# A change to a kernel

A Trainium2 kernel in raw Bass. Each change is traced through the code before it is run; then its result is given, and at the end why.

## The inputs

From the reference program:

~~~python
kernel_name = 'mk_flamingo_gated_d2_seqx_r8_1b5a06'
~~~

The reference program's inputs, by name, type and shape:

~~~text
x: float32 [8, 128, 512]
ctx_4096: float32 [8, 128, 512]
itok_BxS2_0_2047: int32 [8, 128]
g_xattn: float32 [2]
g_ffn: float32 [2]
L0_ffn_gate: float32 [8, 16]
L0_ffn_kernel: float32 [512, 512]
L0_ffn_bias: float32 [512]
L0_ffn_lora_A: float32 [16, 32, 512]
L0_ffn_lora_B: float32 [16, 512, 32]
L0_ffn_lora_A_shared: float32 [32, 512]
L0_ffn_lora_B_shared: float32 [512, 32]
L1_xattn_Wq: float32 [512, 512]
L1_xattn_Wk: float32 [512, 128]
L1_xattn_Wv: float32 [512, 128]
L1_xattn_Wo: float32 [512, 512]
L1_ffn_W_base: float32 [512, 512]
L1_ffn_b_base: float32 [512]
L1_ffn_W_gate: float32 [8, 512]
L1_ffn_W_thr: float32 [1, 512]
L1_ffn_b_thr: float32 [1]
L1_ffn_A: float32 [8, 16, 512]
L1_ffn_B: float32 [8, 512, 16]
~~~

## The kernel

This version passes the check below. Parts that the changes do not touch are left out, as marked.

~~~python
from contextlib import ExitStack
import concourse.bass as bass
import numpy as np
from concourse import mybir
ALU = mybir.AluOpType
ACT = mybir.ActivationFunctionType
AX = mybir.AxisListType
F32 = mybir.dt.float32
F32R = mybir.dt.float32r
I32 = mybir.dt.int32
P = 128
B = 8
D = 512
KC = D // P
SLOTS = 4
GROUPS = B // SLOTS
NL, R0 = 16, 32
H, G, DH = 32, 8, 16
REP = H // G
E, R1 = 8, 16
ER = E * R1
HGW = ER + E + 2
EPS = 1e-5
ROPE_THETA = 10000.0
BANKS = 8
class PsumRing:
    def __init__(self, setup, loop):
        self.place, self.before, self.count = {}, {}, [0] * BANKS
        self.end_of_setup = self.assign(setup, False)
        before = list(self.count)
        self.end_of_loop = self.assign(loop, True)
        self.per = [a - b for a, b in zip(self.count, before)]
# ... lines 33 to 48 left out
    def bank(self, name):
        return self.place[name][0]
    def nth(self, name, it):
        b, n, in_loop = self.place[name]
        return it * self.per[b] + n if in_loop else n
def setup_uses():
    u = [("GREP",)] + [("AEFF", c) for c in range(KC)] + [("LBT", c) for c in range(KC)]
    u += [("BEFF", h) for h in range(GROUPS)]
    u += [("AST",), ("BST",)] + [("AGT", c) for c in range(KC)] + [("MBT",)] + [("WBT", c) for c in range(KC)]
    return u
def loop_uses():
    u = [("CT", s) for s in range(SLOTS)]
    for s in range(SLOTS + 1):
        if s < SLOTS:
            u.append(("XT0", s))
        if s:
            u.append(("SIM", s - 1))
    u += [("CTX0", 0), ("CTX0", 1), ("KV", 0), ("CTX0", 2), ("CTX0", 3), ("KV", 1), ("XT1", 0), ("XT1", 1), ("KV", 2),
          ("AX", 0), ("FFN0", 0), ("XT1", 2), ("FFN0", 1), ("XT1", 3), ("KV", 3), ("AX", 1), ("FFN0", 2), ("XT2", 0),
          ("FFN0", 3), ("XT2", 1), ("Q", 0)]
    for s in range(SLOTS + 1):
        if s >= 2:
            u += [("UT", s - 2, 0), ("UT", s - 2, 1)]
        if s < SLOTS:
            u += [("KT", s)] + ([("Q", 1)] if s == 0 else []) + [("QN", s)]
        if s >= 2:
            u.append(("CNT", s - 2))
        if s == SLOTS:
            u.append(("XT3", 0))
        if s:
            u.append(("MT", s - 1))
        if s < SLOTS:
            u += [("QT", s, gp) for gp in range(G // 2)]
        if s >= 2:
            u.append(("WO", s - 2))
        if 0 < s < SLOTS - 1:
            u.append(("Q", s + 1))
        if s == SLOTS:
            u += [("HG", 0), ("BASE", 0), ("XT3", 1)]
        for g in range(G):
            if s:
                u.append(("S2", s - 1, g))
            if s < SLOTS:
                u.append(("S1", s, g))
            if s and g == 5:
                u.append(("PV", s - 1, 0))
        if s + 2 < SLOTS:
            u.append(("XT2", s + 2))
        if s:
            u.append(("PV", s - 1, 1))
    u += [("HG", 1), ("BASE", 1), ("UT", 3, 0), ("UT", 3, 1), ("XT3", 2), ("CNT", 3), ("HG", 2), ("BASE", 2),
          ("WO", 3), ("HWT", 0), ("HWT", 1), ("FREE", 0), ("FREE", 1), ("XT3", 3), ("HG", 3), ("BASE", 3), ("HWT", 2),
          ("HWT", 3), ("FREE", 2), ("FREE", 3)]
    return u
HT_ORDER = ([("XT1", 0), ("XT1", 1), ("XT1", 2), ("XT1", 3), ("XT2", 0), ("XT2", 1), ("XT2", 2), ("XT2", 3)]
            + [("CNT", 0), ("CNT", 1), ("CNT", 2), ("XT3", 0), ("XT3", 1), ("XT3", 2), ("CNT", 3), ("XT3", 3)])
HT_SIDE = {("XT1", 0): 0, ("XT1", 1): 1, ("XT1", 2): 0, ("XT1", 3): 1, ("XT2", 0): 0, ("XT2", 1): 1, ("XT2", 2): 1,
# ... lines 106 to 108 left out
GATE_STEPS = 11
def build(nc, x, ctx, pos, g_xattn, g_ffn, gate, w0, bias0, lora_a, lora_b, lora_as, lora_bs,
          wq, wk, wv, wo, w_base, b_base, w_gate, w_thr, b_thr, moe_a, moe_b, out):
    ring = PsumRing(setup_uses(), loop_uses())
    with ExitStack() as stack:
        def sb(name, shape, dt=F32):
            return stack.enter_context(nc.sbuf_tensor(name, [P] + shape, dt))
        def sem(name):
            return stack.enter_context(nc.semaphore(name))
# ... lines 118 to 120 left out
        mask_g = sb("mask_g", [2])
# ... lines 122 to 149 left out
        X = sb("X", [SLOTS, D])
        XB = sb("XB", [SLOTS, D])
        C = sb("C", [SLOTS, D])
        V1 = sb("V1", [SLOTS, G, 32])
        KO = sb("KO", [SLOTS, G * DH])
        XN = sb("XN", [2, D])
        HT = sb("HT", [2, KC, 2, P], F32R)
        KT1 = sb("KT1", [2, 2, G * DH])
        KS = sb("KS", [G // 2, 2, 2, 32])
        QN = sb("QN", [2, REP * P], F32R)
        sel_q = sb("sel_q", [G // 2, 6, 32], F32R)
        PR = sb("PR", [SLOTS, P])
        QT = sb("QT", [2, G // 2, REP * P], F32R)
        KBD = sb("KBD", [2, G // 2, 2, P], F32R)
        NM = sb("NM", [REP, G])
        NMHL = sb("NMHL", [REP, 2 * G])
        MT = sb("MT", [REP * P], F32R)
        PT = sb("PT", [G, REP * P])
        CU = sb("CU", [2, REP * P])
        RS = sb("RS", [2, REP, REP])
        AXT = sb("AXT", [2, 2, P], F32R)
        HWT = sb("HWT", [2, 2, P], F32R)
# ... lines 172 to 182 left out
        QO = XB[:, 1]
# ... lines 184 to 194 left out
        psum = [stack.enter_context(nc.psum_tensor(f"bank{n}", [P, 512], F32)) for n in range(BANKS)]
# ... lines 196 to 213 left out
        ct_ready, xt0_ready, max0_ready, exp0_done, sum0_inv, p0_ready = (
            sem(n) for n in ("ct_ready", "xt0_ready", "max0_ready", "exp0_done", "sum0_inv", "p0_ready"))
# ... lines 216 to 227 left out
        def filled_at(name, it=0):
            return filled[ring.bank(name)], ring.nth(name, it) + 1
        def drained(name, it=0):
# ... lines 231 to 266 left out
        def pair_n(p, it):
            return it * (SLOTS // 2) + (p + 1)
        def ln_n(layer, s, it):
            return it * 4 * SLOTS + (layer * SLOTS + s + 1)
        def ht_n(name, it):
            return it * len(HT_ORDER) + (HT_ORDER.index(name) + 1)
        def xb3_n(s, it):
            return it * SLOTS + (XB3_ORDER.index(s) + 1)
        def slot_n(s, it):
            return it * SLOTS + (s + 1)
# ... lines 277 to 309 left out
            def store_group(it):
                for s in range(SLOTS):
                    sp.wait_ge(resid_done, ln_n(3, s, it))
                    sp.dma_start(out[it * SLOTS + s], XB[:, s]).then_inc(out_stored[s], 16)
# ... lines 314 to 359 left out
            def ln_scale(layer, s, it):
                pool.wait_ge(ln_var, ln_n(layer, s, it))
                pool.tensor_tensor(ve[:, s % 2], mv[:, s % 2, 1:2], eps_t[:], ALU.add).then_inc(ln_eps, 1)
                pool.wait_ge(ln_eps, ln_n(layer, s, it))
                pool.tensor_tensor(rstd[:, s % 2], ve[:, s % 2], half_neg[:], ALU.pow).then_inc(ln_rstd, 1)
# ... lines 365 to 372 left out
            def rotate(dst, a, b, done):
                pool.tensor_tensor(dst[0], a[0], b[1], ALU.add).then_inc(done, 1)
                pool.tensor_tensor(dst[1], a[1], b[0], ALU.add).then_inc(done, 1)
            def k_add(s, it):
                pool.wait_ge(k_prod, 2 * slot_n(s, it))
                a, b = (KT1[:, s % 2, j].rearrange("p (g h d) -> p h g d", g=G, h=2) for j in range(2))
                o = KO[:, s].rearrange("p (g h d) -> p h g d", g=G, h=2)
                rotate([o[:, 0], o[:, 1]], [a[:, 0], a[:, 1]], [b[:, 0], b[:, 1]], ko_ready)
            def k_lo(s, it):
                pool.wait_ge(ks_hi, slot_n(s, it))
                pool.tensor_tensor(KS[:, :, :, 1], KO[:, s].rearrange("p (g n) -> p g n", n=32).unsqueeze(2)
                                   .to_broadcast([P, G // 2, 2, 32]), KS[:, :, :, 0], ALU.subtract).then_inc(ks_lo, 1)
            def q_add(s, it):
                pool.wait_ge(q_prod, 2 * slot_n(s, it))
                if s:
                    pool.wait_ge(*filled_at(("QN", s - 1), it))
                a, b = (qr[:, j].rearrange("p (g r h d) -> p h g r d", g=G, r=REP, h=2) for j in range(2))
                o = QO.rearrange("p (r g h d) -> p h g r d", g=G, r=REP, h=2)
                rotate([o[:, 0], o[:, 1]], [a[:, 0], a[:, 1]], [b[:, 0], b[:, 1]], qo_ready)
# ... lines 392 to 427 left out
        def _(act):
# ... lines 429 to 439 left out
            def copy(out_ap, in_ap):
                return act.activation(out_ap, in_ap, ACT.Copy)
# ... lines 442 to 468 left out
            def hi_of_transposed(name, it):
                act.wait_ge(*filled_at(name, it))
                copy(HT[:, 0, :, HT_SIDE[name]], psum[ring.bank(name)][:].rearrange("p (c t) -> p c t", c=KC)
                     ).then_inc(ht_hi, 1)
            def exp0(s, it):
                act.wait_ge(max0_ready, slot_n(s, it))
                act.activation(PR[:, s], psum[ring.bank(("SIM", s))][:, 0:P], ACT.Exp, bias=smx[:, s, 0:1],
                               accum_out=smx[:, s, 1:2]).then_inc(exp0_done, 1)
            def xt0_copy(s, it):
                act.wait_ge(*filled_at(("XT0", s), it))
                act.activation(xt0[:, s % 2], psum[ring.bank(("XT0", s))][:].rearrange("p (c t) -> p c t", c=KC),
                               ACT.Copy, scale=P ** -0.5).then_inc(xt0_ready, 1)
            def a_cat_hi(p, it):
                if p:
                    act.wait_ge(*filled_at(("AX", p - 1), it))
                copy(a_cat[:, 0, :, 0::2], a_eff[:, :, bass.ds(it * SLOTS + 2 * p, 2)]).then_inc(acat_hi, 1)
            def b_cat_hi(p, it):
                act.wait_ge(braw_ready, 2 * pair_n(p, it))
                copy(b_cat[:, 0], b_raw[:]).then_inc(bcat_hi, 1)
            def keys_hi(s, it):
                act.wait_ge(ko_ready, 2 * slot_n(s, it))
                if s:
                    act.wait_ge(*filled_at(("KT", s - 1), it))
                copy(KS[:, :, :, 0].bitcast(F32R), KO[:, s].rearrange("p (g n) -> p g n", n=32).unsqueeze(2)
                     .to_broadcast([P, G // 2, 2, 32])).then_inc(ks_hi, 1)
            def value_heads(s, it):
                act.wait_ge(k_prod, 2 * slot_n(s, it))
                copy(V1[:, s, :, 0:DH], psum[ring.bank(("KV", s))][:, P:2 * P].rearrange("p (g d) -> p g d", g=G)
                     ).then_inc(v_ready, 1)
            def axt_hi_part(p, it):
                act.wait_ge(*filled_at(("AX", p), it))
                copy(AXT[:, 0], psum[ring.bank(("AX", p))][:, 0:2 * P].rearrange("p (s t) -> p s t", s=2)
                     ).then_inc(axt_hi, 1)
            def experts_to_sbuf(s, it):
                act.wait_ge(*filled_at(("HG", s), it))
                copy(hgs[s // 2][:, s % 2], psum[ring.bank(("HG", s))][:, 0:HGW]).then_inc(hg_ready, 1)
            def gate_exponentials(p, it):
                act.wait_ge(gate_args, 2 * pair_n(p, it))
                act.activation(gt[:, 2 * p:2 * p + 2], gt[:, 2 * p:2 * p + 2], ACT.Exp).then_inc(gate_exp, 1)
            def hi_of_experts(s, it):
                act.wait_ge(*filled_at(("HWT", s), it))
                copy(HWT[:, s % 2, 0], psum[ring.bank(("HWT", s))][:, 0:P]).then_inc(hwt_hi, 1)
            with act.Fori(0, GROUPS, 1) as it:
                a_cat_hi(0, it)
                for s in range(SLOTS):
                    act.wait_ge(*filled_at(("CT", s), it))
                    copy(ct[:, s], psum[ring.bank(("CT", s))][:].rearrange("p (c t) -> p c t", c=KC)).then_inc(
                        ct_ready, 1)
                xt0_copy(0, it)
                for s in range(1, SLOTS):
                    xt0_copy(s, it)
                    exp0(s - 1, it)
                exp0(SLOTS - 1, it)
                b_cat_hi(0, it)
                value_heads(0, it)
                value_heads(1, it)
                keys_hi(0, it)
                hi_of_transposed(("XT1", 0), it)
                hi_of_transposed(("XT1", 1), it)
                value_heads(2, it)
                axt_hi_part(0, it)
                a_cat_hi(1, it)
                hi_of_transposed(("XT1", 2), it)
                hi_of_transposed(("XT1", 3), it)
                b_cat_hi(1, it)
                value_heads(3, it)
                axt_hi_part(1, it)
                hi_of_transposed(("XT2", 0), it)
                hi_of_transposed(("XT2", 1), it)
                for s in range(SLOTS + 1):
                    if s < SLOTS:
                        act.wait_ge(*filled_at(("KT", s), it))
                        for g2 in range(2):
                            act.activation(KBD[:, s % 2, :, g2], psum[ring.bank(("KT", s))][:].rearrange(
                                "p (g t) -> p g t", g=G // 2), ACT.Copy, scale=mask_g[:, g2:g2 + 1]).then_inc(
                                kbd_ready, 1)
                        act.wait_ge(*filled_at(("QN", s), it))
                        copy(QN[:, 0], psum[ring.bank(("QN", s))][:]).then_inc(qn_hi, 1)
                    if s >= 2:
                        hi_of_transposed(("CNT", s - 2), it)
                    if s == SLOTS:
                        hi_of_transposed(("XT3", 0), it)
                    if s:
                        act.wait_ge(*filled_at(("MT", s - 1), it))
                        copy(MT[0:2 * G], psum[ring.bank(("MT", s - 1))][0:2 * G]).then_inc(mt_ready, 1)
                    if s < SLOTS:
                        for gp in range(2):
                            act.wait_ge(*filled_at(("QT", s, gp), it))
                            copy(QT[:, s % 2, gp], psum[ring.bank(("QT", s, gp))][:]).then_inc(qt_by_act, 1)
                    if s + 1 < SLOTS:
                        keys_hi(s + 1, it)
# ... lines 560 to 566 left out
                                exp1_done, 1)
                    if s + 2 < SLOTS:
                        hi_of_transposed(("XT2", s + 2), it)
                    if s:
                        act.wait_ge(*filled_at(("PV", s - 1, 0), it))
                        copy(CU[:, 0], psum[ring.bank(("PV", s - 1, 0))][:]).then_inc(cu_by_act, 1)
                experts_to_sbuf(1, it)
                hi_of_transposed(("XT3", 2), it)
                hi_of_transposed(("CNT", 3), it)
                gate_exponentials(0, it)
# ... lines 577 to 585 left out
        def _(dve):
            def recip(out_ap, in_ap):
                return dve.reciprocal(out_ap, in_ap)
# ... lines 589 to 593 left out
            def rope(ins):
                step[0] += 1
                ins.then_inc(rope_step, 1)
                dve.wait_ge(rope_step, step[0])
# ... lines 598 to 626 left out
            def minus_hi(lo_ap, whole, hi_ap):
                return dve.tensor_tensor(lo_ap, whole, hi_ap.bitcast(F32), ALU.subtract)
# ... lines 629 to 662 left out
            def ln_moments(layer, s, it):
                if layer == 0:
                    dve.wait_ge(x_in[s], 16 * (it + 1))
                else:
                    dve.wait_ge(resid_done, ln_n(layer - 1, s, it))
                dve.bn_stats(stats[:, s % 2], X[:, s]).then_inc(ln_stats, 1)
                dve.wait_ge(ln_stats, ln_n(layer, s, it))
                dve.memset(wait_spot[:], 0.0)
                dve.bn_aggr(mv[:, s % 2], stats[:, s % 2]).then_inc(ln_var, 1)
            def ln_normalize(layer, s, it):
                dve.wait_ge(ln_rstd, ln_n(layer, s, it))
                if s >= 2:
                    dve.wait_ge(*filled_at((f"XT{layer}", s - 2), it))
                elif layer:
                    dve.wait_ge(*filled_at((f"XT{layer - 1}", s + 2), it))
                dve.tensor_scalar(XN[:, s % 2], X[:, s], mv[:, s % 2, 0:1], rstd[:, s % 2], ALU.subtract,
                                  ALU.mult).then_inc(xn_ready, 1)
            def lo_of_transposed(name, it):
                dve.wait_ge(ht_hi, ht_n(name, it))
                side = HT_SIDE[name]
                minus_hi(HT[:, 1, :, side], psum[ring.bank(name)][:].rearrange("p (c t) -> p c t", c=KC),
                         HT[:, 0, :, side]).then_inc(ht_lo, 1)
            def residual(layer, s, it):
                name = (("CTX0", "FFN0", "WO", "BASE")[layer], s)
                dve.wait_ge(*filled_at(name, it))
                y = psum[ring.bank(name)][:]
                if layer == 0:
                    dve.tensor_tensor(X[:, s], y, X[:, s], ALU.add).then_inc(resid_done, 1)
                elif layer == 2:
                    dve.scalar_tensor_tensor(out=X[:, s], in0=y, scalar=tg[:, 1:2], in1=X[:, s], op0=ALU.mult,
                                             op1=ALU.add).then_inc(resid_done, 1)
                elif layer == 1:
                    dve.wait_ge(xb_ready, slot_n(s, it))
                    dve.scalar_tensor_tensor(out=X[:, s], in0=y, scalar=tg[:, 2:3], in1=XB[:, s], op0=ALU.mult,
                                             op1=ALU.add).then_inc(resid_done, 1)
                else:
                    dve.wait_ge(xb3_ready, xb3_n(s, it))
                    dve.scalar_tensor_tensor(out=XB[:, s], in0=y, scalar=tg[:, 3:4], in1=XB[:, s], op0=ALU.mult,
                                             op1=ALU.add).then_inc(resid_done, 1)
            def max0(s, it):
                dve.wait_ge(*filled_at(("SIM", s), it))
                dve.tensor_reduce(smx[:, s, 0:1], psum[ring.bank(("SIM", s))][:, 0:P], AX.X, ALU.max,
                                  negate=True).then_inc(max0_ready, 1)
            def probabilities0(s, it):
                dve.wait_ge(exp0_done, slot_n(s, it))
                recip(smx[:, s, 2:3], smx[:, s, 1:2]).then_inc(sum0_inv, 1)
                dve.wait_ge(sum0_inv, slot_n(s, it))
                dve.tensor_scalar(PR[:, s], PR[:, s], smx[:, s, 2:3], tg[:, 0:1], ALU.mult, ALU.mult).then_inc(
                    p0_ready, 1)
            def a_cat_lo(p, it):
                dve.wait_ge(acat_hi, pair_n(p, it))
                minus_hi(a_cat[:, 1, :, 0::2], a_eff[:, :, bass.ds(it * SLOTS + 2 * p, 2)],
                         a_cat[:, 0, :, 0::2]).then_inc(acat_lo, 1)
            def b_raw_rows(p, it):
                if p:
                    dve.wait_ge(*filled_at(("FFN0", 2 * p - 1), it))
                for j in range(2):
                    r = R0 * (2 * p + j)
                    dve.tensor_copy(b_raw[64 * j:64 * j + R0], b_eff[r:r + R0, bass.ds(it, 1)].squeeze(1)
                                    ).then_inc(braw_ready, 1)
            def b_cat_lo(p, it):
                dve.wait_ge(bcat_hi, pair_n(p, it))
                minus_hi(b_cat[:, 1], b_raw[:], b_cat[:, 0]).then_inc(bcat_lo, 1)
            def axt_lo_part(p, it):
                dve.wait_ge(axt_hi, pair_n(p, it))
                minus_hi(AXT[:, 1], psum[ring.bank(("AX", p))][:, 0:2 * P].rearrange("p (s t) -> p s t", s=2),
                         AXT[:, 0]).then_inc(axt_lo, 1)
            def rotate_products(src, cos_out, sin_out, heads, s, it, done):
                c = rope_cos[:, bass.ds(it * SLOTS + s, 1)].to_broadcast([P, 2 * heads, DH // 2])
                t = rope_sin[:, bass.ds(it * SLOTS + s, 1)].rearrange("p b h d -> p b (h d)").to_broadcast(
                    [P, heads, DH])
                dve.tensor_tensor(cos_out.rearrange("p (h d) -> p h d", d=DH // 2),
                                  src.rearrange("p (h d) -> p h d", d=DH // 2), c, ALU.mult).then_inc(done, 1)
                dve.tensor_tensor(sin_out.rearrange("p (h d) -> p h d", d=DH),
                                  src.rearrange("p (h d) -> p h d", d=DH), t, ALU.mult).then_inc(done, 1)
            def k_products(s, it):
                dve.wait_ge(*filled_at(("KV", s), it))
                if s >= 2:
                    dve.wait_ge(ko_ready, 2 * slot_n(s - 2, it))
                rotate_products(psum[ring.bank(("KV", s))][:, 0:G * DH], KT1[:, s % 2, 0], KT1[:, s % 2, 1], G, s,
                                it, k_prod)
            def q_products(s, it):
                dve.wait_ge(*filled_at(("Q", s), it))
                rotate_products(psum[ring.bank(("Q", s))][:], qr[:, 0], qr[:, 1], H, s, it, q_prod)
            def negative_max(s, it):
                dve.wait_ge(max1_done, it * G * SLOTS + G * (s + 1))
                dve.tensor_copy(NMHL[:, :, 0:G].bitcast(F32R), NM[:]).then_inc(nm_hi, 1)
                dve.wait_ge(nm_hi, slot_n(s, it))
                dve.tensor_tensor(NMHL[:, :, G:2 * G], NM[:], NMHL[:, :, 0:G], ALU.subtract).then_inc(nm_lo, 1)
            def attention_rows(s, half, it):
                name = ("UT", s, half)
                n = it * 2 * SLOTS + (2 * s + half + 1)
                dve.wait_ge(*filled_at(name, it))
                u = psum[ring.bank(name)][:].rearrange("p (r j w) -> p r j w", r=REP, j=REP)
                recip(RS[:, half], u[:, :, :, DH]).then_inc(rs_ready, 1)
                dve.wait_ge(rs_ready, n)
                o = cn[:, half * (D // 2):(half + 1) * (D // 2)].rearrange("p (j r d) -> p r j d", j=REP, r=REP)
                dve.tensor_tensor(o, u[:, :, :, 0:DH], RS[:, half].unsqueeze(3).to_broadcast([P, REP, REP, DH]),
                                  ALU.mult).then_inc(cn_ready, 1)
            with dve.Fori(0, GROUPS, 1) as it:
# ... lines 763 to 767 left out
                ln_moments(0, 2, it)
                ln_normalize(0, 1, it)
                ln_moments(0, 3, it)
                max0(0, it)
                ln_normalize(0, 2, it)
                max0(1, it)
                probabilities0(0, it)
                ln_normalize(0, 3, it)
                max0(2, it)
                probabilities0(1, it)
                max0(3, it)
                probabilities0(2, it)
                probabilities0(3, it)
                b_cat_lo(0, it)
                for s in range(2):
                    residual(0, s, it)
                    ln_moments(1, s, it)
                ln_normalize(1, 0, it)
                k_products(0, it)
                ln_normalize(1, 1, it)
                for s in (2, 3):
                    residual(0, s, it)
                    ln_moments(1, s, it)
                k_products(1, it)
                lo_of_transposed(("XT1", 0), it)
                ln_normalize(1, 2, it)
                lo_of_transposed(("XT1", 1), it)
                ln_normalize(1, 3, it)
                k_products(2, it)
                axt_lo_part(0, it)
                a_cat_lo(1, it)
                residual(1, 0, it)
                ln_moments(2, 0, it)
# ... lines 801 to 816 left out
                ln_normalize(2, 2, it)
                q_products(0, it)
                ln_normalize(2, 3, it)
                for s in range(SLOTS + 1):
                    if s >= 2:
                        attention_rows(s - 2, 0, it)
                        attention_rows(s - 2, 1, it)
                    if s < SLOTS:
                        dve.wait_ge(qn_hi, slot_n(s, it))
                        minus_hi(QN[:, 1], psum[ring.bank(("QN", s))][:], QN[:, 0]).then_inc(qn_lo, 1)
                    if s >= 2:
                        lo_of_transposed(("CNT", s - 2), it)
                    if s == SLOTS:
                        lo_of_transposed(("XT3", 0), it)
                    if s < SLOTS:
                        for gp in range(2, 4):
                            dve.wait_ge(*filled_at(("QT", s, gp), it))
                            dve.tensor_copy(QT[:, s % 2, gp], psum[ring.bank(("QT", s, gp))][:]).then_inc(
                                qt_by_dve, 1)
                    if s + 1 < SLOTS and s < 2:
                        q_products(s + 1, it)
                    if s >= 2:
                        residual(2, s - 2, it)
                        ln_moments(3, s - 2, it)
                    if s + 1 < SLOTS and s >= 2:
                        q_products(s + 1, it)
                    if s == SLOTS:
                        lo_of_transposed(("XT3", 1), it)
                    if s < SLOTS:
                        for g in range(G):
                            gp, m = g // 2, g % 2
                            dve.wait_ge(*filled_at(("S1", s, g), it))
                            dve.tensor_reduce(NM[:, 2 * m:2 * m + 2, 2 * gp:2 * gp + 2],
                                              psum[ring.bank(("S1", s, g))][:].rearrange(
                                                  "p (r g t) -> p r g t", r=2, g=2), AX.X, ALU.max,
# ... lines 852 to 854 left out
                        ln_normalize(3, s - 2, it)
                    if s + 2 < SLOTS:
                        lo_of_transposed(("XT2", s + 2), it)
                    if s:
                        dve.wait_ge(*filled_at(("PV", s - 1, 1), it))
                        dve.tensor_copy(CU[:, 1], psum[ring.bank(("PV", s - 1, 1))][:]).then_inc(cu_by_dve, 1)
                count = [0]
                def gate_op(ins):
                    count[0] += 1
                    ins.then_inc(gate_step, 1)
                    dve.wait_ge(gate_step, it * (SLOTS // 2 * GATE_STEPS) + count[0])
# ... lines 866 to 896 left out
                def lo_of_experts(s):
                    dve.wait_ge(hwt_hi, slot_n(s, it))
                    minus_hi(HWT[:, s % 2, 1], psum[ring.bank(("HWT", s))][:, 0:P], HWT[:, s % 2, 0]).then_inc(
                        hwt_lo, 1)
# ... lines 901 to 919 left out
        def _(pe):
            def wait_each(waits, it):
                first, now = waits(0), waits(it)
                for n, (signal, value) in enumerate(first):
                    others = [(v, m) for m, (sg, v) in enumerate(first) if sg is signal and m != n]
                    if all((value, n) > other for other in others):
                        pe.wait_ge(*now[n])
            def take(name, it=0, data=lambda it: []):
                before = ring.before[name]
                wait_each(lambda it: ([drained(before, it)] if before is not None else []) + data(it), it)
                return psum[ring.bank(name)]
# ... lines 931 to 988 left out
            def contexts(s, it):
                pe.wait_ge(ctx_in[s], 16 * (it + 1))
                transposes(("CT", s), [C[:, s, c * P:(c + 1) * P] for c in range(KC)], it)
            def normalized(layer, s, it):
                pe.wait_ge(xn_ready, ln_n(layer, s, it))
                transposes((f"XT{layer}", s), [XN[:, s % 2, c * P:(c + 1) * P] for c in range(KC)], it)
            def scores0(s, it):
                bank = take(("SIM", s), it, lambda it: [(ct_ready, slot_n(s, it)), (xt0_ready, slot_n(s, it))])
                for c in range(KC):
                    mm = pe.matmul(bank[:, 0:P], xt0[:, s % 2, c], ct[:, s, c], start=(c == 0), stop=(c == KC - 1))
                mm.then_inc(filled[ring.bank(("SIM", s))], 1)
            def context0(s, it):
                pe.wait_ge(p0_ready, slot_n(s, it))
                pe.matmul(take(("CTX0", s), it)[:], PR[:, s], C[:, s], start=True, stop=True).then_inc(
                    filled[ring.bank(("CTX0", s))], 1)
            def keys_values(s, it):
                bank = take(("KV", s), it)
                for c in range(KC):
                    mm = pe.matmul(bank[:, 0:2 * P], ct[:, s, c], wkv[:, c], start=(c == 0), stop=(c == KC - 1))
                mm.then_inc(filled[ring.bank(("KV", s))], 1)
            def lora_down(p, it):
                pe.wait_ge(acat_lo, pair_n(p, it))
                pe.wait_ge(ht_lo, ht_n(("XT1", 2 * p + 1), it))
                bank = take(("AX", p), it)
                split_products(bank[:, 0:2 * P], lambda i, c: a_cat[:, i, c].rearrange("p b r -> p (b r)"),
                               lambda j, c: HT[:, j, c].rearrange("p s t -> p (s t)"), KC).then_inc(
                    filled[ring.bank(("AX", p))], 1)
            def ffn0(s, it):
                bank, half = take(("FFN0", s), it), slice(64 * (s % 2), 64 * (s % 2) + 64)
                split_products(bank[:], lambda i, c: HT[:, i, c, s % 2], lambda j, c: w0_s[:, j, c], KC, last=False)
                pe.wait_ge(axt_lo, pair_n(s // 2, it))
                pe.wait_ge(bcat_lo, pair_n(s // 2, it))
                split_products(bank[:], lambda i, c: AXT[half, i, s % 2], lambda j, c: b_cat[half, j], 1,
                               first=False).then_inc(filled[ring.bank(("FFN0", s))], 1)
            def queries(s, it):
                side = HT_SIDE[("XT2", s)]
                bank = take(("Q", s), it, lambda it: [(ht_lo, ht_n(("XT2", s), it))])
                split_products(bank[:], lambda i, c: HT[:, i, c, side], lambda j, c: wq_s[:, j, c], KC).then_inc(
                    filled[ring.bank(("Q", s))], 1)
            def keys_on_rows(s, it):
                pe.wait_ge(ks_lo, slot_n(s, it))
                transposes(("KT", s), [KS[:, gp].rearrange("p a b n -> p (a b n)") for gp in range(G // 2)], it)
            def queries_to_rows(s, it):
                pe.wait_ge(qo_ready, 2 * slot_n(s, it))
                transposes(("QN", s), [QO[:, r * P:(r + 1) * P] for r in range(REP)], it)
            def queries_on_rows(s, gp, it):
                bank = take(("QT", s, gp), it, lambda it: [(qn_lo, slot_n(s, it))])
                sel = sel_q[:, gp].rearrange("p b n -> p (b n)")
                pe.matmul(bank[:], sel[:, 0:P], QN[:, 0], start=True, stop=False)
                pe.matmul(bank[:], sel[:, 64:64 + P], QN[:, 1], start=False, stop=True).then_inc(
                    filled[ring.bank(("QT", s, gp))], 1)
# ... lines 1040 to 1048 left out
            def max_on_rows(s, it):
                pe.wait_ge(nm_lo, slot_n(s, it))
                bank = take(("MT", s), it)
                for r in range(REP):
                    mm = pe.transpose(bank[0:2 * G, r * P:(r + 1) * P], NMHL[:, r], ident[:])
                mm.then_inc(filled[ring.bank(("MT", s))], 1)
            def scores_less_max(s, g, it):
                bank = take(("S2", s, g), it, lambda it: [(mt_ready, slot_n(s, it))])
                pe.matmul(bank[:], KBD[:, s % 2, g // 2, g % 2], QT[:, s % 2, g // 2], start=True, stop=False)
                pe.matmul(bank[:], pick_g[:, g:g + 1].to_broadcast([P, P]), MT[:], start=False, stop=True).then_inc(
                    filled[ring.bank(("S2", s, g))], 1)
            def values(s, half, it):
                bank = take(("PV", s, half), it, lambda it: [
                    (v_ready, slot_n(s, it)), (exp1_done, it * G * SLOTS + (G * s + 4 * (half + 1)))])
                for j in range(4):
                    g = 4 * half + j
                    mm = pe.matmul(bank[32 * j:32 * j + 32], V1[:, s, g], PT[:, g], start=True, stop=True)
                mm.then_inc(filled[ring.bank(("PV", s, half))], 1)
            def values_to_tokens(s, half, it):
                transposes(("UT", s, half), [CU[:, half, r * P:(r + 1) * P] for r in range(REP)], it,
                           lambda it: [(cu_by_dve if half else cu_by_act, slot_n(s, it))])
            def outputs_on_rows(s, it):
                pe.wait_ge(cn_ready, 2 * slot_n(s, it))
                transposes(("CNT", s), [cn[:, c * P:(c + 1) * P] for c in range(KC)], it)
            def attention_out(s, it):
                bank = take(("WO", s), it, lambda it: [(ht_lo, ht_n(("CNT", s), it))])
                side = HT_SIDE[("CNT", s)]
                split_products(bank[:], lambda i, c: HT[:, i, c, side], lambda j, c: wo_s[:, j, c], KC).then_inc(
                    filled[ring.bank(("WO", s))], 1)
            def experts_down(s, it):
                side = HT_SIDE[("XT3", s)]
                bank = take(("HG", s), it, lambda it: [(ht_lo, ht_n(("XT3", s), it))])
                split_products(bank[:, 0:HGW], lambda i, c: HT[:, i, c, side], lambda j, c: ag_s[:, j, c],
                               KC).then_inc(filled[ring.bank(("HG", s))], 1)
            def base(s, it):
                side = HT_SIDE[("XT3", s)]
                split_products(take(("BASE", s), it)[:], lambda i, c: HT[:, i, c, side], lambda j, c: wb_s[:, j, c],
                               KC, last=False)
            def experts_on_rows(s, it):
                pe.wait_ge(hw_ready, slot_n(s, it))
                transposes(("HWT", s), [hgs[s // 2][:, s % 2, 0:ER]], it)
            def experts_up(s, it):
                pe.wait_ge(hwt_lo, slot_n(s, it))
                split_products(psum[ring.bank(("BASE", s))][:], lambda i, c: HWT[:, s % 2, i], lambda j, c: mb_s[:, j],
                               1, first=False).then_inc(filled[ring.bank(("BASE", s))], 1)
            with pe.Fori(0, GROUPS, 1) as it:
                for s in range(SLOTS):
                    contexts(s, it)
                for s in range(SLOTS + 1):
                    if s < SLOTS:
                        normalized(0, s, it)
                    if s:
                        scores0(s - 1, it)
                context0(0, it)
                context0(1, it)
                keys_values(0, it)
                context0(2, it)
                context0(3, it)
                keys_values(1, it)
                normalized(1, 0, it)
                normalized(1, 1, it)
                keys_values(2, it)
# ... lines 1111 to 1119 left out
                ffn0(3, it)
                normalized(2, 1, it)
                queries(0, it)
                for s in range(SLOTS + 1):
                    if s >= 2:
                        values_to_tokens(s - 2, 0, it)
                        values_to_tokens(s - 2, 1, it)
                    if s < SLOTS:
                        keys_on_rows(s, it)
                        if s == 0:
                            queries(1, it)
                        queries_to_rows(s, it)
                    if s >= 2:
                        outputs_on_rows(s - 2, it)
                    if s == SLOTS:
                        normalized(3, 0, it)
                    if s:
                        max_on_rows(s - 1, it)
                    if s < SLOTS:
                        for gp in range(G // 2):
                            queries_on_rows(s, gp, it)
                    if s >= 2:
                        attention_out(s - 2, it)
                    if 0 < s < SLOTS - 1:
                        queries(s + 1, it)
                    if s == SLOTS:
                        experts_down(0, it)
                        base(0, it)
# ... lines 1148 to 1154 left out
                            values(s - 1, 0, it)
                    if s + 2 < SLOTS:
                        normalized(2, s + 2, it)
                    if s:
                        values(s - 1, 1, it)
                experts_down(1, it)
                base(1, it)
                values_to_tokens(3, 0, it)
                values_to_tokens(3, 1, it)
                normalized(3, 2, it)
                outputs_on_rows(3, it)
                experts_down(2, it)
                base(2, it)
                attention_out(3, it)
                experts_on_rows(0, it)
                experts_on_rows(1, it)
                experts_up(0, it)
                experts_up(1, it)
                normalized(3, 3, it)
                experts_down(3, it)
                base(3, it)
                experts_on_rows(2, it)
# ... lines 1177 to 1180 left out
_INS = ["x", "ctx_4096", "itok_BxS2_0_2047", "g_xattn", "g_ffn", "L0_ffn_gate", "L0_ffn_kernel", "L0_ffn_bias",
# ... lines 1182 to 1184 left out
def kernel(**inputs):
# ... lines 1186 to 1189 left out
    for name in _INS:
        a = np.ascontiguousarray(inputs[name])
        arrays[f"in_{name}"] = a
        args.append(nc.dram_tensor(f"in_{name}", a.shape, mybir.dt.from_np(a.dtype), kind="ExternalInput").ap())
    args.append(nc.dram_tensor("out_0", (B, P, D), F32, kind="ExternalOutput").ap())
# ... lines 1195 to 1198 left out
~~~

## The check

Each version is built for the chip and then run in the instruction-level simulator with its race detector on. The run must end, and the outputs must be finite and agree with the reference within bounds. A version can fail by a data race, a semaphore race, a deadlock, NaN or inf, wrong values, a read of memory that it has not written, or a refusal by the build. The simulator fills memory that was never written with NaN and refuses most reads of bytes that still belong to an earlier tile.

## Change 1, to the kernel above

~~~diff
--- before.py
+++ after.py
@@ -58,31 +58,25 @@
     return u
 def loop_uses():
     u = [("CT", s) for s in range(SLOTS)]
-    for s in range(SLOTS + 1):
-        if s < SLOTS:
-            u.append(("XT0", s))
-        if s:
-            u.append(("SIM", s - 1))
-    u += [("CTX0", 0), ("CTX0", 1), ("KV", 0), ("CTX0", 2), ("CTX0", 3), ("KV", 1), ("XT1", 0), ("XT1", 1), ("KV", 2),
+    u += [("XT0", 0), ("XT0", 1), ("KV", 0), ("SIM", 0), ("XT0", 2), ("SIM", 1), ("XT0", 3), ("SIM", 2), ("SIM", 3),
+          ("CTX0", 0), ("CTX0", 1), ("KV", 1), ("CTX0", 2), ("CTX0", 3), ("XT1", 0), ("XT1", 1), ("KV", 2),
           ("AX", 0), ("FFN0", 0), ("XT1", 2), ("FFN0", 1), ("XT1", 3), ("KV", 3), ("AX", 1), ("FFN0", 2), ("XT2", 0),
-          ("FFN0", 3), ("XT2", 1), ("Q", 0)]
+          ("FFN0", 3), ("XT2", 1), ("Q", 0), ("KT", 0), ("Q", 1), ("QN", 0)]
     for s in range(SLOTS + 1):
         if s >= 2:
             u += [("UT", s - 2, 0), ("UT", s - 2, 1)]
-        if s < SLOTS:
-            u += [("KT", s)] + ([("Q", 1)] if s == 0 else []) + [("QN", s)]
+        if s:
+            u.append(("MT", s - 1))
         if s >= 2:
             u.append(("CNT", s - 2))
         if s == SLOTS:
             u.append(("XT3", 0))
-        if s:
-            u.append(("MT", s - 1))
+        if 0 < s < SLOTS - 1:
+            u.append(("Q", s + 1))
         if s < SLOTS:
             u += [("QT", s, gp) for gp in range(G // 2)]
         if s >= 2:
             u.append(("WO", s - 2))
-        if 0 < s < SLOTS - 1:
-            u.append(("Q", s + 1))
         if s == SLOTS:
             u += [("HG", 0), ("BASE", 0), ("XT3", 1)]
         for g in range(G):
@@ -94,11 +88,13 @@
                 u.append(("PV", s - 1, 0))
         if s + 2 < SLOTS:
             u.append(("XT2", s + 2))
+        if s + 1 < SLOTS:
+            u += [("KT", s + 1), ("QN", s + 1)]
         if s:
             u.append(("PV", s - 1, 1))
-    u += [("HG", 1), ("BASE", 1), ("UT", 3, 0), ("UT", 3, 1), ("XT3", 2), ("CNT", 3), ("HG", 2), ("BASE", 2),
-          ("WO", 3), ("HWT", 0), ("HWT", 1), ("FREE", 0), ("FREE", 1), ("XT3", 3), ("HG", 3), ("BASE", 3), ("HWT", 2),
-          ("HWT", 3), ("FREE", 2), ("FREE", 3)]
+    u += [("HG", 1), ("BASE", 1), ("UT", 3, 0), ("UT", 3, 1), ("XT3", 2), ("CNT", 3), ("HG", 2), ("WO", 3),
+          ("BASE", 2), ("HWT", 0), ("HWT", 1), ("FREE", 0), ("XT3", 3), ("FREE", 1), ("HG", 3), ("BASE", 3),
+          ("HWT", 2), ("HWT", 3), ("FREE", 2), ("FREE", 3)]
     return u
 HT_ORDER = ([("XT1", 0), ("XT1", 1), ("XT1", 2), ("XT1", 3), ("XT2", 0), ("XT2", 1), ("XT2", 2), ("XT2", 3)]
             + [("CNT", 0), ("CNT", 1), ("CNT", 2), ("XT3", 0), ("XT3", 1), ("XT3", 2), ("CNT", 3), ("XT3", 3)])
@@ -499,6 +495,14 @@
                 act.wait_ge(*filled_at(("AX", p), it))
                 copy(AXT[:, 0], psum[ring.bank(("AX", p))][:, 0:2 * P].rearrange("p (s t) -> p s t", s=2)
                      ).then_inc(axt_hi, 1)
+            def key_blocks(s, it):
+                act.wait_ge(*filled_at(("KT", s), it))
+                for g2 in range(2):
+                    act.activation(KBD[:, s % 2, :, g2], psum[ring.bank(("KT", s))][:].rearrange(
+                        "p (g t) -> p g t", g=G // 2), ACT.Copy, scale=mask_g[:, g2:g2 + 1]).then_inc(kbd_ready, 1)
+            def queries_hi(s, it):
+                act.wait_ge(*filled_at(("QN", s), it))
+                copy(QN[:, 0], psum[ring.bank(("QN", s))][:]).then_inc(qn_hi, 1)
             def experts_to_sbuf(s, it):
                 act.wait_ge(*filled_at(("HG", s), it))
                 copy(hgs[s // 2][:, s % 2], psum[ring.bank(("HG", s))][:, 0:HGW]).then_inc(hg_ready, 1)
@@ -515,42 +519,39 @@
                     copy(ct[:, s], psum[ring.bank(("CT", s))][:].rearrange("p (c t) -> p c t", c=KC)).then_inc(
                         ct_ready, 1)
                 xt0_copy(0, it)
-                for s in range(1, SLOTS):
-                    xt0_copy(s, it)
-                    exp0(s - 1, it)
-                exp0(SLOTS - 1, it)
+                xt0_copy(1, it)
+                exp0(0, it)
+                xt0_copy(2, it)
+                exp0(1, it)
+                xt0_copy(3, it)
+                exp0(2, it)
+                exp0(3, it)
+                value_heads(0, it)
                 b_cat_hi(0, it)
-                value_heads(0, it)
-                value_heads(1, it)
                 keys_hi(0, it)
                 hi_of_transposed(("XT1", 0), it)
                 hi_of_transposed(("XT1", 1), it)
+                value_heads(1, it)
+                axt_hi_part(0, it)
                 value_heads(2, it)
-                axt_hi_part(0, it)
                 a_cat_hi(1, it)
                 hi_of_transposed(("XT1", 2), it)
                 hi_of_transposed(("XT1", 3), it)
                 b_cat_hi(1, it)
+                axt_hi_part(1, it)
                 value_heads(3, it)
-                axt_hi_part(1, it)
                 hi_of_transposed(("XT2", 0), it)
                 hi_of_transposed(("XT2", 1), it)
+                key_blocks(0, it)
+                queries_hi(0, it)
                 for s in range(SLOTS + 1):
-                    if s < SLOTS:
-                        act.wait_ge(*filled_at(("KT", s), it))
-                        for g2 in range(2):
-                            act.activation(KBD[:, s % 2, :, g2], psum[ring.bank(("KT", s))][:].rearrange(
-                                "p (g t) -> p g t", g=G // 2), ACT.Copy, scale=mask_g[:, g2:g2 + 1]).then_inc(
-                                kbd_ready, 1)
-                        act.wait_ge(*filled_at(("QN", s), it))
-                        copy(QN[:, 0], psum[ring.bank(("QN", s))][:]).then_inc(qn_hi, 1)
+                    if s:
+                        act.wait_ge(*filled_at(("MT", s - 1), it))
+                        copy(MT[0:2 * G], psum[ring.bank(("MT", s - 1))][0:2 * G]).then_inc(mt_ready, 1)
                     if s >= 2:
                         hi_of_transposed(("CNT", s - 2), it)
                     if s == SLOTS:
                         hi_of_transposed(("XT3", 0), it)
-                    if s:
-                        act.wait_ge(*filled_at(("MT", s - 1), it))
-                        copy(MT[0:2 * G], psum[ring.bank(("MT", s - 1))][0:2 * G]).then_inc(mt_ready, 1)
                     if s < SLOTS:
                         for gp in range(2):
                             act.wait_ge(*filled_at(("QT", s, gp), it))
@@ -567,9 +568,13 @@
                                 exp1_done, 1)
                     if s + 2 < SLOTS:
                         hi_of_transposed(("XT2", s + 2), it)
+                    if s + 1 < SLOTS:
+                        queries_hi(s + 1, it)
                     if s:
                         act.wait_ge(*filled_at(("PV", s - 1, 0), it))
                         copy(CU[:, 0], psum[ring.bank(("PV", s - 1, 0))][:]).then_inc(cu_by_act, 1)
+                    if s + 1 < SLOTS:
+                        key_blocks(s + 1, it)
                 experts_to_sbuf(1, it)
                 hi_of_transposed(("XT3", 2), it)
                 hi_of_transposed(("CNT", 3), it)
@@ -743,7 +748,12 @@
                                 it, k_prod)
             def q_products(s, it):
                 dve.wait_ge(*filled_at(("Q", s), it))
+                if s:
+                    dve.wait_ge(qo_ready, 2 * slot_n(s - 1, it))
                 rotate_products(psum[ring.bank(("Q", s))][:], qr[:, 0], qr[:, 1], H, s, it, q_prod)
+            def queries_lo(s, it):
+                dve.wait_ge(qn_hi, slot_n(s, it))
+                minus_hi(QN[:, 1], psum[ring.bank(("QN", s))][:], QN[:, 0]).then_inc(qn_lo, 1)
             def negative_max(s, it):
                 dve.wait_ge(max1_done, it * G * SLOTS + G * (s + 1))
                 dve.tensor_copy(NMHL[:, :, 0:G].bitcast(F32R), NM[:]).then_inc(nm_hi, 1)
@@ -768,33 +778,34 @@
                 ln_moments(0, 2, it)
                 ln_normalize(0, 1, it)
                 ln_moments(0, 3, it)
+                ln_normalize(0, 2, it)
                 max0(0, it)
-                ln_normalize(0, 2, it)
+                ln_normalize(0, 3, it)
                 max0(1, it)
                 probabilities0(0, it)
-                ln_normalize(0, 3, it)
                 max0(2, it)
                 probabilities0(1, it)
                 max0(3, it)
                 probabilities0(2, it)
                 probabilities0(3, it)
-                b_cat_lo(0, it)
+                k_products(0, it)
                 for s in range(2):
                     residual(0, s, it)
                     ln_moments(1, s, it)
+                b_cat_lo(0, it)
                 ln_normalize(1, 0, it)
-                k_products(0, it)
+                residual(0, 2, it)
                 ln_normalize(1, 1, it)
-                for s in (2, 3):
-                    residual(0, s, it)
-                    ln_moments(1, s, it)
+                residual(0, 3, it)
+                ln_moments(1, 2, it)
+                lo_of_transposed(("XT1", 0), it)
+                lo_of_transposed(("XT1", 1), it)
+                ln_moments(1, 3, it)
                 k_products(1, it)
-                lo_of_transposed(("XT1", 0), it)
                 ln_normalize(1, 2, it)
-                lo_of_transposed(("XT1", 1), it)
+                axt_lo_part(0, it)
                 ln_normalize(1, 3, it)
                 k_products(2, it)
-                axt_lo_part(0, it)
                 a_cat_lo(1, it)
                 residual(1, 0, it)
                 ln_moments(2, 0, it)
@@ -817,34 +828,32 @@
                 ln_normalize(2, 2, it)
                 q_products(0, it)
                 ln_normalize(2, 3, it)
+                q_products(1, it)
+                queries_lo(0, it)
                 for s in range(SLOTS + 1):
                     if s >= 2:
                         attention_rows(s - 2, 0, it)
                         attention_rows(s - 2, 1, it)
-                    if s < SLOTS:
-                        dve.wait_ge(qn_hi, slot_n(s, it))
-                        minus_hi(QN[:, 1], psum[ring.bank(("QN", s))][:], QN[:, 0]).then_inc(qn_lo, 1)
-                    if s >= 2:
                         lo_of_transposed(("CNT", s - 2), it)
                     if s == SLOTS:
                         lo_of_transposed(("XT3", 0), it)
+                    if 0 < s < SLOTS - 1:
+                        q_products(s + 1, it)
                     if s < SLOTS:
                         for gp in range(2, 4):
                             dve.wait_ge(*filled_at(("QT", s, gp), it))
                             dve.tensor_copy(QT[:, s % 2, gp], psum[ring.bank(("QT", s, gp))][:]).then_inc(
                                 qt_by_dve, 1)
-                    if s + 1 < SLOTS and s < 2:
-                        q_products(s + 1, it)
-                    if s >= 2:
+                    if s == SLOTS:
                         residual(2, s - 2, it)
                         ln_moments(3, s - 2, it)
-                    if s + 1 < SLOTS and s >= 2:
-                        q_products(s + 1, it)
-                    if s == SLOTS:
                         lo_of_transposed(("XT3", 1), it)
                     if s < SLOTS:
                         for g in range(G):
                             gp, m = g // 2, g % 2
+                            if s >= 2 and g == G // 2:
+                                residual(2, s - 2, it)
+                                ln_moments(3, s - 2, it)
                             dve.wait_ge(*filled_at(("S1", s, g), it))
                             dve.tensor_reduce(NM[:, 2 * m:2 * m + 2, 2 * gp:2 * gp + 2],
                                               psum[ring.bank(("S1", s, g))][:].rearrange(
@@ -855,6 +864,8 @@
                         ln_normalize(3, s - 2, it)
                     if s + 2 < SLOTS:
                         lo_of_transposed(("XT2", s + 2), it)
+                    if s + 1 < SLOTS:
+                        queries_lo(s + 1, it)
                     if s:
                         dve.wait_ge(*filled_at(("PV", s - 1, 1), it))
                         dve.tensor_copy(CU[:, 1], psum[ring.bank(("PV", s - 1, 1))][:]).then_inc(cu_by_dve, 1)
@@ -1094,17 +1105,20 @@
             with pe.Fori(0, GROUPS, 1) as it:
                 for s in range(SLOTS):
                     contexts(s, it)
-                for s in range(SLOTS + 1):
-                    if s < SLOTS:
-                        normalized(0, s, it)
-                    if s:
-                        scores0(s - 1, it)
+                normalized(0, 0, it)
+                normalized(0, 1, it)
+                keys_values(0, it)
+                scores0(0, it)
+                normalized(0, 2, it)
+                scores0(1, it)
+                normalized(0, 3, it)
+                scores0(2, it)
+                scores0(3, it)
                 context0(0, it)
                 context0(1, it)
-                keys_values(0, it)
+                keys_values(1, it)
                 context0(2, it)
                 context0(3, it)
-                keys_values(1, it)
                 normalized(1, 0, it)
                 normalized(1, 1, it)
                 keys_values(2, it)
@@ -1120,28 +1134,26 @@
                 ffn0(3, it)
                 normalized(2, 1, it)
                 queries(0, it)
+                keys_on_rows(0, it)
+                queries(1, it)
+                queries_to_rows(0, it)
                 for s in range(SLOTS + 1):
                     if s >= 2:
                         values_to_tokens(s - 2, 0, it)
                         values_to_tokens(s - 2, 1, it)
-                    if s < SLOTS:
-                        keys_on_rows(s, it)
-                        if s == 0:
-                            queries(1, it)
-                        queries_to_rows(s, it)
+                    if s:
+                        max_on_rows(s - 1, it)
                     if s >= 2:
                         outputs_on_rows(s - 2, it)
                     if s == SLOTS:
                         normalized(3, 0, it)
-                    if s:
-                        max_on_rows(s - 1, it)
+                    if 0 < s < SLOTS - 1:
+                        queries(s + 1, it)
                     if s < SLOTS:
                         for gp in range(G // 2):
                             queries_on_rows(s, gp, it)
                     if s >= 2:
                         attention_out(s - 2, it)
-                    if 0 < s < SLOTS - 1:
-                        queries(s + 1, it)
                     if s == SLOTS:
                         experts_down(0, it)
                         base(0, it)
@@ -1155,6 +1167,9 @@
                             values(s - 1, 0, it)
                     if s + 2 < SLOTS:
                         normalized(2, s + 2, it)
+                    if s + 1 < SLOTS:
+                        keys_on_rows(s + 1, it)
+                        queries_to_rows(s + 1, it)
                     if s:
                         values(s - 1, 1, it)
                 experts_down(1, it)
@@ -1164,13 +1179,13 @@
                 normalized(3, 2, it)
                 outputs_on_rows(3, it)
                 experts_down(2, it)
+                attention_out(3, it)
                 base(2, it)
-                attention_out(3, it)
                 experts_on_rows(0, it)
                 experts_on_rows(1, it)
                 experts_up(0, it)
+                normalized(3, 3, it)
                 experts_up(1, it)
-                normalized(3, 3, it)
                 experts_down(3, it)
                 base(3, it)
                 experts_on_rows(2, it)
~~~

### Trace

**Step 1. The hunks, in order.**
- `loop_uses`: KV 0 moves before SIM 0 and KV 1 before CTX0 2. KT and QN of s+1 go to the end of trip s. MT now precedes CNT, and Q(s+1) precedes QT. WO 3 and BASE 2 swap, as do XT3 3 and FREE 1.
- ACT: `key_blocks` and `queries_hi` become functions (KBD, QN[:, 0], `kbd_ready`, `qn_hi`). `value_heads`, `axt_hi_part` and the MT copy move.
- DVE: `q_products` gains a `qo_ready` wait and `queries_lo` is new. `max0`, `k_products`, `b_cat_lo`, `lo_of_transposed` and `ln_moments` move. `residual(2, s-2)` and `ln_moments(3, s-2)` move into the S1 loop at `g == G // 2`.
- PE: the same moves as in `loop_uses`, with `keys_values(0, it)` now before `scores0(0, it)`.

**Step 2. Do `loop_uses` and the PE order agree?** Printed PE calls give XT0 0, XT0 1, KV 0, SIM 0, XT0 2, SIM 1, XT0 3, SIM 2, SIM 3, CTX0 0, CTX0 1, KV 1, and so on, as in the list. In trip s they give UT, MT, CNT, XT3 0, Q, QT, WO, then later XT2, KT, QN, PV 1, again as listed. The tail puts `normalized(3, 3)` between the two `experts_up` calls, matching FREE 0, XT3 3, FREE 1. The lists agree.

**Step 3. KBD and QN.** `key_blocks(s+1)` writes KBD[(s+1) % 2], last read by S1 and S2 of s-1. It waits for KT s+1, which PE issues after the S2 group of s-1. The Trainium skill's TensorE page states that matmuls start and complete in program order, so that wait covers the readers. QN s+1 likewise is filled after the QT matmuls of s, so `queries_hi(s+1)` overwrites nothing still wanted.

**Step 4. qr.** The earlier `q_products(1)` would overwrite qr while the Pool add for s=0 reads it. The new `dve.wait_ge(qo_ready, 2 * slot_n(s - 1, it))` asks for 2 at s=1, it=0: both adds of `rotate`. Closed.

**Step 5. HT, MT, NMHL.** ACT's HT order remains XT1 0..3, XT2 0..3, CNT 0..2, XT3 0, as in `HT_ORDER`. Q 2 is issued in trip 1 before XT2 3, and CNT 0 still precedes Q 3. MT s-1 still precedes the S1 group of s, whose fills gate the next `negative_max`. These orders hold.

**Step 6. Who orders ct[:, 0] before KV 0?** The writer is ACT: `copy(ct[:, s], ...).then_inc(ct_ready, 1)`. The reader is `keys_values`: `bank = take(("KV", s), it)`, then `pe.matmul(bank[:, 0:2 * P], ct[:, s, c], ...)`. It passes no data wait. The only printed PE wait on `ct_ready` as data is in `scores0`. Before the change, `keys_values(0)` followed all four `scores0` calls, so `ct_ready` had reached 4 at it=0. Now PE runs contexts 0..3, `normalized(0, 0)`, `normalized(0, 1)`, `keys_values(0)`, and only then `scores0(0)`.

**Step 7. Can another wait supply the edge?** `normalized` waits for `xn_ready`; that chain goes through DVE `ln_normalize`, Pool `ln_scale` and DVE `ln_moments`, and ends at `x_in`. No printed line there waits for the ct copy. An `a_cat_lo(0)` would wait for `acat_hi`, which ACT increments before the ct copies.

The bank wait remains. `assign` and `drained` are left out. KV 0 is the seventh use of the trip: CT 0..3, XT0 0, XT0 1, KV 0. With eight banks, all returned by the FREE entries and taken in turn, the seventh use follows a bank of setup or the previous trip, not CT 0. Its drain would say nothing about the current `ct_ready`. The PE's own fill of CT 0 precedes the ACT copy and does not cover it either. ACT's write of ct[:, 0] and PE's read are therefore unordered at it=0, and again at it=1. KV 1 to KV 3 come after `scores0(3)` and are covered.

**Step 8. Early KV bank reuse.** Taking banks in turn, KV 0 (index 6) is followed by CTX0 1 (index 14). That waits for `k_products(0)` and `value_heads(0)`, which come after `probabilities0(3)` and `exp0(3)`. Both depend on SIM 3 (index 12), already issued. No cycle. FFN0 2 after KV 2 and Q 1 after KV 3 depend on earlier work too.

**Step 9. The residual inside the S1 loop.** At s=2, DVE reduces S1 g=0..3 and only then runs `residual(2, 0)`, which drains WO 0. After WO 0 the uses are S2 0, S1 0, S2 1, S1 1, S2 2, S1 2, S2 3, S1 3: S1 3 is the eighth. If eight banks are taken in turn, S1 3 has WO 0's bank and its `take` waits for `resid_done`. DVE reaches that residual only after `dve.wait_ge(*filled_at(("S1", s, g), it))` for g=3. PE waits for DVE and DVE for PE. Previously the residual ran before the S1 loop. This is a deadlock under that bank order, which the left-out `assign` decides.

**Step 10. The end of a trip.** PV(0, 0) is followed by S2 6, S1 6, S2 7, S1 7, XT2 3, KT 2, QN 2, then PV(0, 1) in the same bank. ACT's PV 0 copy comes after `queries_hi(2)`, which needs QN 2 only. QN 2 needs `qo_ready`, and the Pool add there waits for QN 1. No cycle among printed lines.

**Step 11. Weighing.** Two faults stand. The unordered ct[:, 0] access lies near the start of the first trip and has no printed wait to close it. The S1 3 cycle lies in trip s=2, much later, and rests on the bank order. With the race detector on, the ct access is met first. The forecast is a data race on ct between ACT's copy and PE's KV 0 matmuls, with the deadlock as second candidate.

Verdict before the run: it fails with a data race (chance of passing: 5 in 100).

### Result

The version failed with a data race.

~~~text
RaceCondition: Single-core race (core 0)
READ(PT) without proper synchronization with prior op WRITE(PT) which is Activation instruction #33, but this READ is only synchronized with Activation instructions through #32.
Prior Instruction I-440 : ACT Activation wait:S[filled0]>=R[Activation_tmp_437] out=[dt.float32@PT_set:[[4096, 128], [1, 512]]] in=[dt.float32@bank0_set:[[512, 128], [1, 512]], 0, 1, 0] func=ActivationFunctionType.Copy  update:S[ct_ready]++1
Current Instruction I-1855 :  PE Matmult out=[dt.float32@bank6_set:[[512, 128], [1, 256]]] in=[dt.float32@wkv_set:[[1024, 128], [1, 256]], dt.float32@PT_set:[[4096, 128], [1, 128]]] start_tensor_calc=True stop_tensor_calc=False tile_size=(128, 128) tile_position=(0, 0) 
~~~

## Trying a fix

Step 6 found the race: ACT #33, I-440, writes ct from bank0 and increments `ct_ready`; PE I-1855 reads PT_set storage into bank6 without that wait. `keys_values` needs its own count. Bank numbers support step 9's cycle too, so `residual` must precede the g=3 wait.

~~~diff
--- before.py
+++ after.py
@@ -852,5 +852,5 @@
                         for g in range(G):
                             gp, m = g // 2, g % 2
-                            if s >= 2 and g == G // 2:
+                            if s >= 2 and g == G // 2 - 1:
                                 residual(2, s - 2, it)
                                 ln_moments(3, s - 2, it)
@@ -1014,5 +1014,5 @@
                     filled[ring.bank(("CTX0", s))], 1)
             def keys_values(s, it):
-                bank = take(("KV", s), it)
+                bank = take(("KV", s), it, lambda it: [(ct_ready, slot_n(s, it))])
                 for c in range(KC):
                     mm = pe.matmul(bank[:, 0:2 * P], ct[:, s, c], wkv[:, c], start=(c == 0), stop=(c == KC - 1))
~~~

KV s now waits for `slot_n(s, it)` copies on `ct_ready`, which ACT makes in slot order and before anything that needs KV. The residual now drains WO before DVE waits for S1 3, so the bank cycle opens, while `resid_done` keeps its order. The left-out Pool order and DVE tail remain a risk: XT3 3 now precedes the second `experts_up`. Passing is more likely than not. Chance of passing: 72 in 100.

The patched version passed the check.

The pass confirms the patched version, with both edits in; it was not run on a chip. The `ct_ready` wait cures the race, and KV 0 keeps its new place before SIM 0. The residual runs one reduction earlier, before S1 3. No run tested that hunk alone, and the cycle it removes rests on the left-out `assign` and `drained`, so it is not shown that the residual had to move. A PE wait on `ct_ready` just before `keys_values(0, it)` would serve as well.

## Why change 1 failed

The deciding rule is in the Trainium skill's overview: engines run in parallel and only a semaphore orders them. Before the change, the `scores0` calls placed ahead of `keys_values(0, it)` had already made PE wait for all four ct copies of the trip. The line that places `ct` on PT is left out. A chip is exposed too, since the matmul may read PT before the copy lands. Whether it would on a given run is not run.

The trace in hindsight. The forecast of a data race was right. Step 6 decided it, and step 7 excluded the other edges; both hold.

Steps 7 to 10 rested on banks taken in turn, with `assign` and `drained` left out. Bank0 for CT 0 and bank6 for KV 0, the first and seventh uses, support that order.

The doubt about a covering bank wait is settled against the change. The step 9 deadlock is not settled, as no run had the first fault mended and the residual left at `g == G // 2`. The recount holds: S1 3 is the eighth use after WO 0. The patched version does not have that cycle, because the residual runs at g=3 before DVE waits for S1 3.

To carry over. When a reader on one engine is moved ahead of the call whose wait used to cover its operand, check that a wait in the moved call, or one still ahead of it on that engine, orders it after the write. A wait for the output bank covers the input only if the drain it waits for is itself ordered after that write.
